# Splitting the last output tile of the final batch into two column pieces through matmul, scaling, residual add and store

A Trainium2 kernel in raw Bass, reviewed for correctness before it was run.

## The reference

~~~python
import numpy as np
import jax
import jax.numpy as jnp
def _softmax(x, axis=-1):
    return jax.nn.softmax(x, axis=axis)
def _gelu(x):
    return jax.nn.gelu(x, approximate=True)
def _silu(x):
    return jax.nn.silu(x)
def _sigmoid(x):
    return jax.nn.sigmoid(x)
def _layernorm(x, axis=-1, eps=1e-05):
    m = jnp.mean(x, axis=axis, keepdims=True)
    v = jnp.var(x, axis=axis, keepdims=True)
    return (x - m) / jnp.sqrt(v + eps)
def _scatter_add(tgt, idx, src, axis=0):
    return tgt.at[idx].add(src)
def _segment_sum(src, seg, n):
    return jax.ops.segment_sum(src, seg, n)
kernel_name = 'mk_xattn_seq_d1_seqx_r2_f7251e'
def setup_inputs(seed: int=0):
    np.random.seed(seed)
    _w = jnp.asarray
    def _rec_inputs():
        import jax
        import jax.numpy as jnp
        _rk = jax.random.key(seed)
        x = -0.000125 + 0.9999 * jax.random.normal(jax.random.fold_in(_rk, 1), (8, 512, 1024), jnp.float32)
        _lenS = 512 - jax.random.randint(jax.random.fold_in(_rk, 7), (8,), 0, max(1, 512 // 4) + 1, jnp.int32)
        _lenS2 = 512 - jax.random.randint(jax.random.fold_in(_rk, 8), (8,), 0, max(1, 512 // 4) + 1, jnp.int32)
        _ctx_2048P = jax.random.normal(jax.random.fold_in(_rk, 11), (8, 16, 1024), jnp.float32)
        _ctx_2048c = jax.random.dirichlet(jax.random.fold_in(_rk, 511), 0.3 * jnp.ones((16,), jnp.float32), (8, 512))
        _ctx_2048t = jnp.einsum('bsk,bkd->bsd', _ctx_2048c, _ctx_2048P)
        _ctx_2048t = _ctx_2048t * jax.lax.rsqrt(jnp.mean(jnp.square(_ctx_2048t)) + 1e-12) * 0.953939
        ctx_2048 = -1.52775e-05 + 0.999936 * (_ctx_2048t + 0.3 * jax.random.normal(jax.random.fold_in(_rk, 611), (8, 512, 1024), jnp.float32))
        return (x, ctx_2048)
    x, ctx_2048 = _rec_inputs()
    def _L0_xattn_setup():
        import jax, jax.numpy as jnp
        import numpy as np
        B, C, CI, N = (16, 512, 256, 1024)
        EPS = 1e-05
        def _conv1x1(w, b, x):
            return jnp.einsum('oc,bcn->bon', w, x) + b[None, :, None]
        key = jax.random.key(seed)
        ks = jax.random.split(key, 14)
        s = 0.02
        return {'x': jax.random.normal(ks[0], (B, C, N), jnp.float32), 'x_2': jax.random.normal(ks[1], (B, C, N), jnp.float32), 'theta_w': jax.random.normal(ks[2], (CI, C), jnp.float32) * s, 'theta_b': jax.random.normal(ks[3], (CI,), jnp.float32) * s, 'phi_w': jax.random.normal(ks[4], (CI, C), jnp.float32) * s, 'phi_b': jax.random.normal(ks[5], (CI,), jnp.float32) * s, 'g_w': jax.random.normal(ks[6], (CI, C), jnp.float32) * s, 'g_b': jax.random.normal(ks[7], (CI,), jnp.float32) * s, 'w_w': jax.random.normal(ks[8], (C, CI), jnp.float32) * s, 'w_b': jax.random.normal(ks[9], (C,), jnp.float32) * s, 'bn_gamma': jax.random.normal(ks[10], (C,), jnp.float32), 'bn_beta': jax.random.normal(ks[11], (C,), jnp.float32), 'bn_mean': jax.random.normal(ks[12], (C,), jnp.float32), 'bn_var': jax.random.uniform(ks[13], (C,), jnp.float32, 0.5, 1.5)}
    _L0_xattn_all = _L0_xattn_setup()
    _L0_xattn_in = {k: v for k, v in _L0_xattn_all.items() if k in ('theta_w', 'theta_b', 'phi_w', 'phi_b', 'g_w', 'g_b', 'w_w', 'w_b', 'bn_gamma', 'bn_beta', 'bn_mean', 'bn_var')}
    del _L0_xattn_all
    return {'x': x, 'ctx_2048': ctx_2048, 'L0_xattn_theta_w': _L0_xattn_in['theta_w'], 'L0_xattn_theta_b': _L0_xattn_in['theta_b'], 'L0_xattn_phi_w': _L0_xattn_in['phi_w'], 'L0_xattn_phi_b': _L0_xattn_in['phi_b'], 'L0_xattn_g_w': _L0_xattn_in['g_w'], 'L0_xattn_g_b': _L0_xattn_in['g_b'], 'L0_xattn_w_w': _L0_xattn_in['w_w'], 'L0_xattn_w_b': _L0_xattn_in['w_b'], 'L0_xattn_bn_gamma': _L0_xattn_in['bn_gamma'], 'L0_xattn_bn_beta': _L0_xattn_in['bn_beta'], 'L0_xattn_bn_mean': _L0_xattn_in['bn_mean'], 'L0_xattn_bn_var': _L0_xattn_in['bn_var']}
def reference(x, ctx_2048, L0_xattn_theta_w, L0_xattn_theta_b, L0_xattn_phi_w, L0_xattn_phi_b, L0_xattn_g_w, L0_xattn_g_b, L0_xattn_w_w, L0_xattn_w_b, L0_xattn_bn_gamma, L0_xattn_bn_beta, L0_xattn_bn_mean, L0_xattn_bn_var):
    import jax
    import jax.numpy as jnp
    def _L0_xattn_ref(x, x_2, theta_w, theta_b, phi_w, phi_b, g_w, g_b, w_w, w_b, bn_gamma, bn_beta, bn_mean, bn_var):
        import jax, jax.numpy as jnp
        import numpy as np
        B, C, CI, N = (16, 512, 256, 1024)
        EPS = 1e-05
        def _conv1x1(w, b, x):
            return jnp.einsum('oc,bcn->bon', w, x) + b[None, :, None]
        g_x = _conv1x1(g_w, g_b, x_2).transpose(0, 2, 1)
        theta_x = _conv1x1(theta_w, theta_b, x).transpose(0, 2, 1)
        phi_x = _conv1x1(phi_w, phi_b, x_2)
        W = jnp.einsum('bnc,bcm->bnm', theta_x, phi_x) / phi_x.shape[-1]
        y = jnp.einsum('bnm,bmc->bnc', W, g_x).transpose(0, 2, 1)
        wy = _conv1x1(w_w, w_b, y)
        inv_std = jax.lax.rsqrt(bn_var + EPS)
        wy = bn_gamma[None, :, None] * (wy - bn_mean[None, :, None]) * inv_std[None, :, None] + bn_beta[None, :, None]
        return wy + x
    x = _L0_xattn_ref(x, ctx_2048, L0_xattn_theta_w, L0_xattn_theta_b, L0_xattn_phi_w, L0_xattn_phi_b, L0_xattn_g_w, L0_xattn_g_b, L0_xattn_w_w, L0_xattn_w_b, L0_xattn_bn_gamma, L0_xattn_bn_beta, L0_xattn_bn_mean, L0_xattn_bn_var)
    return x
_drawn_inputs = setup_inputs
def setup_inputs(seed=0):
    import zlib
    import numpy as np
    out = dict(_drawn_inputs(seed))
    spreads = {}
    factors = {'L0_xattn_theta_b': 8.0, 'L0_xattn_phi_b': 8.0, 'L0_xattn_g_b': 8.0, 'L0_xattn_w_b': 4.83}
    for name, (base, spread) in spreads.items():
        noise = np.random.default_rng([zlib.crc32(name.encode()), seed]).standard_normal(out[name].shape)
        drawn = base * np.exp(spread * noise) if base else spread * noise
        out[name] = jnp.asarray(drawn.astype(out[name].dtype))
    for name, factor in factors.items():
        out[name] = (out[name] * factor).astype(out[name].dtype)
    return out
~~~

## The kernel before

This version passed the check below.

~~~python
from contextlib import ExitStack
import concourse.bass as bass
from concourse import mybir
P = 128
BANKS = 8
BANK = 512
def xattn(nc, x, ctx_in, theta_wT, phi_wT, g_w, w_wT, columns, rows, out):
    f32 = mybir.dt.float32
    f32r = mybir.dt.float32r
    ALU = mybir.AluOpType
    ACT = mybir.ActivationFunctionType
    B, C, N = x.shape
    CI = theta_wT.shape[1]
    CB, IB, NB = C // P, CI // P, N // P
    NH = N // BANK
    Q = 32
    QUARTERS = P // Q
    NQ = N // QUARTERS
    EPS = 1e-5
    SLOTS = 4
    OUTS = CB * NH
    FOLD_STEPS = 2 * QUARTERS + 1
    BW = P + 2
    RING = 3
    V_BANK = BANKS - CB
    WARM_UP = 8
    THETA_B, PHI_B, G_B = 0, IB, 2 * IB
    W_B, MEAN, BETA, GAMMA, VAR = (3 * IB + n * CB for n in range(5))
    COLS = columns.shape[1]
    TASKS = (["S0", "S1", "S2", "S3", "theta0", "mirror0", "mirror1", "theta1"]
             + ["T0", "T1", "T2", "T3", "L0", "L1", "theta2", "theta3"] + [f"out{n}" for n in range(OUTS)])
    PER_BATCH = len(TASKS)
    def done(b, task):
        return PER_BATCH * b + BANKS + TASKS.index(task) + 1
    def half_of(n):
        return n // (2 * NH) * 2 + n % 2, n // 2 % NH
    def reusable(b, task):
        return done(b, task) - BANKS
    S_BLOCKS = [slice(0, 3), slice(1, 4), slice(2, 4), slice(0, 4, 3)]
    WHOLE = [(slice(1, 3), slice(1, 3)), (slice(2, 4), slice(1, 3)), (slice(3, 4), slice(1, 2)), (slice(0, 1), slice(0, 1))]
    MIRRORS = [[(0, 1), (0, 2), (1, 2)], [(1, 3), (2, 3), (3, 0)]]
    with ExitStack() as ctx:
        def sb(name, shape, dt=f32):
            return ctx.enter_context(nc.sbuf_tensor(name, shape, dt))
        def sem(name):
            return ctx.enter_context(nc.semaphore(name))
        Z = sb("Z", [P, C // Q, NQ])
        X = sb("X", [P, CB, N])
        XH, XL = sb("XH", [P, CB, N], f32r), sb("XL", [P, CB, N], f32r)
        ZTH, ZTL = sb("ZTH", [P, NB, CB, BW], f32r), sb("ZTL", [P, NB, CB, BW], f32r)
        ring = sb("ring", [P, RING, C])
        full = sb("full", [P, CB, CB, P])
        SH, SL = sb("SH", [P, CB, CB, P], f32r), sb("SL", [P, CB, CB, P], f32r)
        thH, thL = sb("thH", [P, IB, N], f32r), sb("thL", [P, IB, N], f32r)
        TH, TL = sb("TH", [P, CB, CI], f32r), sb("TL", [P, CB, CI], f32r)
        LH, LL = sb("LH", [P, IB, C], f32r), sb("LL", [P, IB, C], f32r)
        stage = sb("stage", [P, SLOTS, BANK])
        phiT = sb("phiT", [P, CB, CI])
        phiTH, phiTL = sb("phiTH", [P, CB, CI], f32r), sb("phiTL", [P, CB, CI], f32r)
        thetaTH, thetaTL = sb("thetaTH", [P, CB, CI], f32r), sb("thetaTL", [P, CB, CI], f32r)
        VH, VL = sb("VH", [P, CB, C], f32r), sb("VL", [P, CB, C], f32r)
        cols = sb("cols", [P, COLS])
        phi_b_row = sb("phi_b_row", [P, CI])
        h_row = sb("h_row", [P, C])
        ident = sb("ident", [P, P])
        ones = sb("ones", [P, P])
        zsum = sb("zsum", [P, CB])
        phi_sum_parts = sb("phi_sum_parts", [P, CI])
        quarter_sums = sb("quarter_sums", [P, CI // Q])
        phi_b_folded = sb("phi_b_folded", [Q, CI // Q])
        phi_sum = sb("phi_sum", [P, IB])
        shift = sb("shift", [P, CB])
        scale = sb("scale", [P, CB])
        full_rows = full[:, :, :, :].rearrange("p a b c -> p a (b c)")
        T_full = full_rows[:, 0:2, :].rearrange("p a (b i) -> p (a b) i", i=CI)
        L_full = full_rows[:, 2:4, :]
        phi_sum_turned = full_rows[:, CB - 1, P:P + CI]
        folded = phi_sum_parts[0:Q, 0:QUARTERS * CI // Q].rearrange("q (a g) -> q a g", a=QUARTERS)
        newton = phi_sum_parts[:, 0:3 * CB].rearrange("p (n j) -> p n j", j=CB)
        gw_raw, wwT_raw = stage[:, 0:IB, :], stage[:, IB:2 * IB, :]
        h_parts = full_rows[:, 0:IB, :]
        thetaT_raw = full_rows[:, 2:4, :].rearrange("p a (b i) -> p (a b) i", i=CI)
        bank = [ctx.enter_context(nc.psum_tensor(f"bank{i}", [P, BANK], f32)) for i in range(BANKS)]
        def bank_of(task):
            return bank[TASKS.index(task) % BANKS]
        params_loaded, thetaT_loaded, phiT_loaded = sem("params_loaded"), sem("thetaT_loaded"), sem("phiT_loaded")
        slot_moved = [sem(f"slot_moved{i}") for i in range(SLOTS)]
        z_loaded = [sem(f"z_loaded{a}") for a in range(QUARTERS)]
        x_loaded = [sem(f"x_loaded{j}") for j in range(CB)]
        ident_zeroed, ident_made, ones_made = sem("ident_zeroed"), sem("ident_made"), sem("ones_made")
        var_ready, rooted, chained = sem("var_ready"), sem("rooted"), sem("chained")
        scales_made, h_parts_step = sem("scales_made"), sem("h_parts_step")
        z_half_loaded = [sem(f"z_half_loaded{a}") for a in range(QUARTERS)]
        scaled = sem("scaled")
        v_rounded, w_rounded = sem("v_rounded"), sem("w_rounded")
        theta_w_split, phi_w_split = sem("theta_w_split"), sem("phi_w_split")
        filled, drained = sem("filled"), sem("drained")
        zt_made, zt_rounded, zt_split = sem("zt_made"), sem("zt_rounded"), sem("zt_split")
        x_rounded, x_split = sem("x_rounded"), sem("x_split")
        s_rounded, mirror_rounded, theta_rounded = sem("s_rounded"), sem("mirror_rounded"), sem("theta_rounded")
        parts_step, turned, quarters_summed = sem("parts_step"), sem("turned"), sem("quarters_summed")
        fold_step = sem("fold_step")
        t_rounded, t_split, l_rounded, l_split = sem("t_rounded"), sem("t_split"), sem("l_rounded"), sem("l_split")
        PARTS = ((0, 0), (0, 1), (1, 0))
        ZT, XX, SS, THETA, TT, LX = (ZTH, ZTL), (XH, XL), (SH, SL), (thH, thL), (TH, TL), (LH, LL)
        THETA_W, PHI_W, VV = (thetaTH, thetaTL), (phiTH, phiTL), (VH, VL)
        def ring_blocks(n):
            return ring[:, n % RING, :].rearrange("p (a c) -> p a c", c=P)
        def s_row(t, i):
            return t[:, i, S_BLOCKS[i], :]
        def s_bank(i):
            n = len(range(CB)[S_BLOCKS[i]])
            return bank_of(f"S{i}")[:, 0:n * BW].rearrange("p (a c) -> p a c", c=BW)
        def mirrored(t, n):
            bk = bank_of(f"mirror{n}")[:, 0:3 * P].rearrange("p (a c) -> p a c", c=P)
            if n == 0:
                return (t[:, 1:3, 0, :], bk[:, 0:2, :]), (t[:, 2, 1, :], bk[:, 2, :])
            return (t[:, 3, 1:3, :], bk[:, 0:2, :]), (t[:, 0, 3, :], bk[:, 2, :])
        block = ctx.enter_context(nc.Block())
        @block.sync
        def _(sp):
            def load_z(b):
                for a in range(QUARTERS):
                    sp.dma_start(Z[a * Q:(a + 1) * Q, :, :],
                                 ctx_in[b, :, a * NQ:(a + 1) * NQ].rearrange("(g q) n -> q g n", q=Q)
                                 ).then_inc(z_loaded[a], 16)
            def load_x(b, j):
                sp.dma_start(X[:, j, :], x[b, j * P:(j + 1) * P, :]).then_inc(x_loaded[j], 16)
            def store(b, n):
                j, h = half_of(n)
                sp.dma_start(out[b, j * P:(j + 1) * P, h * BANK:(h + 1) * BANK],
                             stage[:, n % SLOTS, :]).then_inc(slot_moved[n % SLOTS], 16)
            def load_weights_of_v(m):
                sp.dma_start(gw_raw[:, m, :], g_w[m * P:(m + 1) * P, :]).then_inc(slot_moved[m], 16)
                sp.dma_start(wwT_raw[:, m, :], w_wT[m * P:(m + 1) * P, :]).then_inc(slot_moved[IB + m], 16)
            def load_first_z(half, loaded):
                for a in range(QUARTERS):
                    at = half * NQ // 2
                    sp.dma_start(Z[a * Q:(a + 1) * Q, :, at:at + NQ // 2],
                                 ctx_in[0, :, a * NQ + at:a * NQ + at + NQ // 2].rearrange("(g q) n -> q g n", q=Q)
                                 ).then_inc(loaded[a], 16)
            load_weights_of_v(0)
            sp.dma_start(cols[:, :], columns).then_inc(params_loaded, 16)
            load_first_z(0, z_half_loaded)
            load_weights_of_v(1)
            load_first_z(1, z_loaded)
            sp.dma_start(thetaT_raw, theta_wT.rearrange("(a p) i -> p a i", p=P)).then_inc(thetaT_loaded, 16)
            load_x(0, 0)
            load_x(0, 1)
            sp.dma_start(phiT[:, :, :], phi_wT.rearrange("(a p) i -> p a i", p=P)).then_inc(phiT_loaded, 16)
            sp.dma_start(phi_b_row[:, :], rows.to_broadcast([P, CI])).then_inc(phiT_loaded, 16)
            load_x(0, 2)
            load_x(0, 3)
            with sp.Fori(0, B - 1) as b:
                sp.wait_ge(zt_made, NB * b + NB)
                load_z(b + 1)
                for n in range(OUTS):
                    sp.wait_ge(drained, done(b, f"out{n}"))
                    store(b, n)
                    j, h = half_of(n)
                    if h == NH - 1:
                        load_x(b + 1, j)
            for n in range(OUTS):
                sp.wait_ge(drained, done(B - 1, f"out{n}"))
                store(B - 1, n)
            for i in range(SLOTS):
                sp.wait_ge(slot_moved[i], 16 * (1 + B * OUTS // SLOTS))
        @block.gpsimd
        def _(pool):
            nc.gpsimd.memset(ident[:, :], 0.0).then_inc(ident_zeroed, 1)
            nc.gpsimd.memset(ones[:, :], 1.0).then_inc(ones_made, 1)
            pool.wait_ge(ident_zeroed, 1)
            nc.gpsimd.affine_select(out=ident[:, :], in_=ident[:, :], compare_op=ALU.not_equal, fill=1.0, base=0,
                                    pattern=[[-1, P]], channel_multiplier=1).then_inc(ident_made, 1)
            pool.wait_ge(params_loaded, 16)
            for m in range(IB):
                pool.wait_ge(slot_moved[IB + m], 16)
                nc.gpsimd.tensor_scalar(h_parts[:, m, :], wwT_raw[:, m, :], cols[:, G_B + m:G_B + m + 1], None,
                                        ALU.mult).then_inc(h_parts_step, 1)
            pool.wait_ge(h_parts_step, IB)
            nc.gpsimd.tensor_tensor(h_parts[:, 0, :], h_parts[:, 0, :], h_parts[:, 1, :],
                                    ALU.add).then_inc(h_parts_step, 1)
            for n, (lowest, raw, high, split) in enumerate(((thetaTL, thetaT_raw, thetaTH, theta_w_split),
                                                            (phiTL, phiT, phiTH, phi_w_split))):
                pool.wait_ge(w_rounded, n + 1)
                nc.gpsimd.tensor_tensor(lowest[:, :, :], raw[:, :, :], high[:, :, :].bitcast(f32),
                                        ALU.subtract).then_inc(split, 1)
            by_block = phi_b_folded[:, :].rearrange("q (m s) -> q m s", s=QUARTERS)
            pool.wait_ge(phi_w_split, 1)
            for s in range(QUARTERS):
                if s > 0:
                    pool.wait_ge(fold_step, s)
                nc.gpsimd.tensor_scalar(by_block[:, :, s], cols[s * Q:(s + 1) * Q, PHI_B:PHI_B + IB], float(N), None,
                                        ALU.mult).then_inc(fold_step, 1)
            def fold(b):
                pool.wait_ge(quarters_summed, b + 1)
                for a in range(QUARTERS):
                    pool.wait_ge(fold_step, FOLD_STEPS * b + QUARTERS + a)
                    if a == 0:
                        nc.gpsimd.tensor_tensor(folded[:, a, :], quarter_sums[0:Q, :], phi_b_folded[:, :],
                                                ALU.add).then_inc(fold_step, 1)
                    else:
                        nc.gpsimd.tensor_tensor(folded[:, a, :], quarter_sums[a * Q:(a + 1) * Q, :],
                                                ones[a * Q:(a + 1) * Q, 0:CI // Q], ALU.mult).then_inc(fold_step, 1)
                pool.wait_ge(fold_step, FOLD_STEPS * b + 2 * QUARTERS)
                nc.gpsimd.tensor_tensor(folded[:, 0:2, :], folded[:, 0:2, :], folded[:, 2:4, :],
                                        ALU.add).then_inc(fold_step, 1)
                pair = folded[:, 0:2, :].rearrange("q a (m s) -> q a m s", s=QUARTERS)
                for s in range(QUARTERS):
                    pool.wait_ge(fold_step, FOLD_STEPS * b + 2 * QUARTERS + 1 + s)
                    nc.gpsimd.tensor_tensor(phi_sum[s * Q:(s + 1) * Q, :], pair[:, 0, :, s], pair[:, 1, :, s],
                                            ALU.add).then_inc(fold_step, 1)
            with pool.Fori(0, B) as b:
                fold(b)
        @block.scalar
        def _(act):
            def round_zt(b, n):
                act.wait_ge(zt_made, NB * b + n + 1)
                nc.scalar.copy(ZTH[:, n, :, 0:P], ring_blocks(n)).then_inc(zt_rounded, 1)
            def round_x(b, j):
                act.wait_ge(x_loaded[j], 16 * b + 16)
                nc.scalar.copy(XH[:, j, :], X[:, j, :]).then_inc(x_rounded, 1)
            def round_s(b, i):
                act.wait_ge(filled, done(b, f"S{i}"))
                blocks, at = WHOLE[i]
                nc.scalar.copy(zsum[:, i:i + 1], s_bank(i)[:, 0, P:P + 1])
                nc.scalar.copy(full[:, i, blocks, :], s_bank(i)[:, at, 0:P])
                nc.scalar.copy(s_row(SH, i), s_bank(i)[:, :, 0:P]).then_inc(s_rounded, 1)
            def round_theta(b, n):
                m, h = n % IB, n // IB
                act.wait_ge(filled, done(b, f"theta{n}"))
                nc.scalar.activation(thH[:, m, h * BANK:(h + 1) * BANK], bank_of(f"theta{n}")[:, :],
                                     ACT.Identity, bias=cols[:, THETA_B + m:THETA_B + m + 1]).then_inc(theta_rounded, 1)
            def round_mirror(b, n):
                act.wait_ge(filled, done(b, f"mirror{n}"))
                for place, made in mirrored(SH, n):
                    last = nc.scalar.copy(place, made)
                last.then_inc(mirror_rounded, 1)
            def round_t(b, i):
                act.wait_ge(drained, done(b, f"T{i}"))
                nc.scalar.copy(TH[:, i, :], T_full[:, i, :]).then_inc(t_rounded, 1)
            def round_l(b, m):
                act.wait_ge(drained, done(b, f"L{m}"))
                nc.scalar.copy(LH[:, m, :], L_full[:, m, :]).then_inc(l_rounded, 1)
            def scale_out(b, n):
                j, _ = half_of(n)
                act.wait_ge(filled, done(b, f"out{n}"))
                act.wait_ge(slot_moved[n % SLOTS], 16 * (OUTS // SLOTS) * b + 16 * (n // SLOTS + 1))
                nc.scalar.activation(stage[:, n % SLOTS, :], bank_of(f"out{n}")[:, :], ACT.Identity,
                                     bias=shift[:, j:j + 1], scale=scale[:, j:j + 1]).then_inc(scaled, 1)
            def batch(b, last):
                def round_next_zt(n):
                    if not last:
                        round_zt(b + 1, n)
                round_s(b, 0)
                round_x(b, 0)
                round_x(b, 1)
                round_s(b, 1)
                round_x(b, 2)
                round_x(b, 3)
                round_s(b, 2)
                round_s(b, 3)
                round_next_zt(0)
                round_next_zt(1)
                round_theta(b, 0)
                round_mirror(b, 0)
                round_mirror(b, 1)
                round_theta(b, 1)
                for i in range(CB):
                    round_t(b, i)
                    if i < CB - 1:
                        round_next_zt(2 + i)
                round_next_zt(5)
                round_next_zt(6)
                round_next_zt(7)
                round_l(b, 0)
                round_l(b, 1)
                round_theta(b, 2)
                round_theta(b, 3)
                for n in range(OUTS):
                    scale_out(b, n)
            act.wait_ge(var_ready, 1)
            nc.scalar.activation(newton[:, 1, :], newton[:, 0, :], ACT.Sqrt).then_inc(rooted, 1)
            for n in range(NB):
                round_zt(0, n)
            act.wait_ge(filled, BANKS)
            nc.scalar.copy(h_row[:, :], bank[V_BANK - 1][:, :]).then_inc(drained, 1)
            act.wait_ge(thetaT_loaded, 16)
            nc.scalar.copy(thetaTH[:, :, :], thetaT_raw).then_inc(w_rounded, 1)
            act.wait_ge(phiT_loaded, 32)
            nc.scalar.copy(phiTH[:, :, :], phiT[:, :, :]).then_inc(w_rounded, 1)
            for i in range(CB):
                nc.scalar.copy(VH[:, i, :], bank[V_BANK + i][:, :]).then_inc(v_rounded, 1)
            act.wait_ge(theta_w_split, 1)
            act.wait_ge(scales_made, 1)
            with act.Fori(0, B - 1) as b:
                batch(b, False)
            batch(B - 1, True)
        @block.vector
        def _(dve):
            links = [0]
            def link(instruction):
                links[0] += 1
                instruction.then_inc(chained, 1)
                dve.wait_ge(chained, links[0])
            def low(dst, whole, high):
                return nc.vector.tensor_tensor(dst, whole, high.bitcast(f32), ALU.subtract)
            def make_zt(b, n, first=False):
                if not first:
                    dve.wait_ge(zt_split, NB * b + n - RING + 1)
                nc.vector.transpose(ring[:, n % RING, :].rearrange("p (g q) -> p g q", q=Q),
                                    Z[:, :, n * Q:(n + 1) * Q]).then_inc(zt_made, 1)
            def split_zt(b, n):
                dve.wait_ge(zt_rounded, NB * b + n + 1)
                low(ZTL[:, n, :, 0:P], ring_blocks(n), ZTH[:, n, :, 0:P]).then_inc(zt_split, 1)
            def split_x(b, j):
                dve.wait_ge(x_rounded, CB * b + j + 1)
                low(XL[:, j, :], X[:, j, :], XH[:, j, :]).then_inc(x_split, 1)
            def split_s(b, i):
                dve.wait_ge(s_rounded, CB * b + i + 1)
                low(s_row(SL, i), s_bank(i)[:, :, 0:P], s_row(SH, i)).then_inc(drained, 1)
            def sum_phi(b, j):
                if j == 0:
                    nc.vector.tensor_scalar(phi_sum_parts[:, :], phiT[:, 0, :], zsum[:, 0:1], None,
                                            ALU.mult).then_inc(parts_step, 1)
                    return
                dve.wait_ge(parts_step, CB * b + j)
                nc.vector.scalar_tensor_tensor(out=phi_sum_parts[:, :], in0=phiT[:, j, :], scalar=zsum[:, j:j + 1],
                                               in1=phi_sum_parts[:, :], op0=ALU.mult,
                                               op1=ALU.add).then_inc(parts_step, 1)
            def turn_phi_sum(b):
                dve.wait_ge(parts_step, CB * b + CB)
                nc.vector.transpose(phi_sum_turned, phi_sum_parts[:, :]).then_inc(turned, 1)
            def sum_quarters(b):
                dve.wait_ge(turned, b + 1)
                nc.vector.tensor_reduce(quarter_sums[:, :], phi_sum_turned.rearrange("p (g q) -> p g q", q=Q),
                                        mybir.AxisListType.X, ALU.add).then_inc(quarters_summed, 1)
            def split_theta(b, n):
                m, h = n % IB, n // IB
                part = slice(h * BANK, (h + 1) * BANK)
                dve.wait_ge(theta_rounded, IB * NH * b + n + 1)
                nc.vector.scalar_tensor_tensor(out=thL[:, m, part], in0=bank_of(f"theta{n}")[:, :],
                                               scalar=cols[:, THETA_B + m:THETA_B + m + 1],
                                               in1=thH[:, m, part].bitcast(f32),
                                               op0=ALU.add, op1=ALU.subtract).then_inc(drained, 1)
            def split_mirror(b, n):
                dve.wait_ge(mirror_rounded, 2 * b + n + 1)
                for (place, made), (high, _) in zip(mirrored(SL, n), mirrored(SH, n)):
                    last = low(place, made, high)
                last.then_inc(drained, 1)
            def whole_t(b, i):
                dve.wait_ge(filled, done(b, f"T{i}"))
                nc.vector.scalar_tensor_tensor(out=T_full[:, i, :], in0=phi_b_row[:, :], scalar=zsum[:, i:i + 1],
                                               in1=bank_of(f"T{i}")[:, 0:CI],
                                               op0=ALU.mult, op1=ALU.add).then_inc(drained, 1)
            def split_t(b, i):
                dve.wait_ge(t_rounded, CB * b + i + 1)
                low(TL[:, i, :], T_full[:, i, :], TH[:, i, :]).then_inc(t_split, 1)
            def whole_l(b, m):
                dve.wait_ge(filled, done(b, f"L{m}"))
                nc.vector.scalar_tensor_tensor(out=L_full[:, m, :], in0=h_row[:, :], scalar=phi_sum[:, m:m + 1],
                                               in1=bank_of(f"L{m}")[:, :],
                                               op0=ALU.mult, op1=ALU.add).then_inc(drained, 1)
            def split_l(b, m):
                dve.wait_ge(l_rounded, IB * b + m + 1)
                low(LL[:, m, :], L_full[:, m, :], LH[:, m, :]).then_inc(l_split, 1)
            def add_up(b, n):
                j, h = half_of(n)
                dve.wait_ge(scaled, OUTS * b + n + 1)
                nc.vector.tensor_tensor(stage[:, n % SLOTS, :], stage[:, n % SLOTS, :],
                                        X[:, j, h * BANK:(h + 1) * BANK], ALU.add).then_inc(drained, 1)
            def batch(b, last):
                def make_next_zt(n):
                    if last:
                        return
                    if n == 0:
                        for a in range(QUARTERS):
                            dve.wait_ge(z_loaded[a], 16 * b + 32)
                    make_zt(b + 1, n)
                def split_next_zt(n):
                    if not last:
                        split_zt(b + 1, n)
                split_s(b, 0)
                sum_phi(b, 0)
                split_x(b, 0)
                split_x(b, 1)
                split_s(b, 1)
                sum_phi(b, 1)
                split_x(b, 2)
                split_x(b, 3)
                split_s(b, 2)
                sum_phi(b, 2)
                split_s(b, 3)
                sum_phi(b, 3)
                make_next_zt(0)
                make_next_zt(1)
                split_theta(b, 0)
                split_mirror(b, 0)
                split_mirror(b, 1)
                turn_phi_sum(b)
                split_next_zt(0)
                sum_quarters(b)
                split_next_zt(1)
                split_theta(b, 1)
                whole_t(b, 0)
                make_next_zt(2)
                split_t(b, 0)
                whole_t(b, 1)
                make_next_zt(3)
                split_t(b, 1)
                whole_t(b, 2)
                split_next_zt(2)
                make_next_zt(4)
                split_t(b, 2)
                whole_t(b, 3)
                split_t(b, 3)
                for n in (5, 6, 7):
                    split_next_zt(n - 2)
                    make_next_zt(n)
                dve.wait_ge(fold_step, FOLD_STEPS * b + QUARTERS + FOLD_STEPS)
                whole_l(b, 0)
                whole_l(b, 1)
                split_l(b, 0)
                split_l(b, 1)
                split_next_zt(6)
                split_next_zt(7)
                split_theta(b, 2)
                split_theta(b, 3)
                for n in range(OUTS):
                    add_up(b, n)
            dve.wait_ge(params_loaded, 16)
            v, root, r = (newton[:, n, :] for n in range(3))
            nc.vector.tensor_scalar(v, cols[:, VAR:VAR + CB], EPS, None, ALU.add).then_inc(var_ready, 1)
            for t, value in ((ZTH, 1.0), (ZTL, 0.0)):
                nc.vector.memset(t[:, :, :, P:BW].bitcast(f32), value)
            dve.wait_ge(rooted, 1)
            link(nc.vector.reciprocal(r, root))
            link(nc.vector.tensor_tensor(root, r, r, ALU.mult))
            link(nc.vector.tensor_tensor(root, root, v, ALU.mult))
            link(nc.vector.tensor_scalar(root, root, -0.5, 1.5, ALU.mult, ALU.add))
            link(nc.vector.tensor_tensor(r, r, root, ALU.mult))
            link(nc.vector.tensor_tensor(r, r, cols[:, GAMMA:GAMMA + CB], ALU.mult))
            link(nc.vector.tensor_tensor(shift[:, :], cols[:, W_B:W_B + CB], cols[:, MEAN:MEAN + CB], ALU.subtract))
            link(nc.vector.tensor_tensor(shift[:, :], shift[:, :], r, ALU.mult))
            link(nc.vector.tensor_tensor(shift[:, :], shift[:, :], cols[:, BETA:BETA + CB], ALU.add))
            nc.vector.tensor_scalar(scale[:, :], r, 1.0 / N, None, ALU.mult).then_inc(scales_made, 1)
            for n in range(NB + 1):
                if n < NB:
                    for a in range(QUARTERS):
                        if n == 0:
                            dve.wait_ge(z_half_loaded[a], 16)
                        if n == NB // 2:
                            dve.wait_ge(z_loaded[a], 16)
                    make_zt(0, n, first=n < RING)
                if n > 0:
                    split_zt(0, n - 1)
            for i in range(CB):
                if i == 0:
                    dve.wait_ge(drained, V_BANK)
                dve.wait_ge(v_rounded, i + 1)
                low(VL[:, i, :], bank[V_BANK + i][:, :], VH[:, i, :]).then_inc(drained, 1)
            with dve.Fori(0, B - 1) as b:
                batch(b, False)
            batch(B - 1, True)
        @block.tensor
        def _(pe):
            def product(dst, blocks, wait=None):
                for n, (stationary, moving) in enumerate(blocks):
                    if wait:
                        wait(n)
                    for q, (s, m) in enumerate(PARTS):
                        last = nc.tensor.matmul(dst, stationary(s), moving(m), start=(n == 0 and q == 0),
                                                stop=(n == len(blocks) - 1 and q == len(PARTS) - 1))
                return last
            def gram(b, i):
                pe.wait_ge(drained, reusable(b, f"S{i}"))
                for n in range(NB):
                    if i == 0:
                        pe.wait_ge(zt_split, NB * b + n + 1)
                    for q, (s, m) in enumerate(PARTS):
                        mm = nc.tensor.matmul(s_bank(i), ZT[s][:, n, i, 0:P], ZT[m][:, n, S_BLOCKS[i], :],
                                              start=(n == 0 and q == 0), stop=(n == NB - 1 and q == 2))
                mm.then_inc(filled, 1)
            def theta(b, n):
                m, h = n % IB, n // IB
                pe.wait_ge(drained, reusable(b, f"theta{n}"))
                def x_block_split(j):
                    pe.wait_ge(x_split, CB * b + j + 1)
                product(bank_of(f"theta{n}")[:, :],
                        [(lambda s, j=j: THETA_W[s][:, j, m * P:(m + 1) * P],
                          lambda q, j=j: XX[q][:, j, h * BANK:(h + 1) * BANK]) for j in range(CB)],
                        wait=x_block_split if n == 0 else None).then_inc(filled, 1)
            def mirror(b, n):
                pe.wait_ge(drained, reusable(b, f"mirror{n}"))
                pe.wait_ge(drained, done(b, f"S{MIRRORS[n][-1][0]}"))
                for q, (i, j) in enumerate(MIRRORS[n]):
                    mm = nc.tensor.transpose(bank_of(f"mirror{n}")[:, q * P:(q + 1) * P],
                                             full[:, i, j, :], ident[:, :])
                mm.then_inc(filled, 1)
            def batch(b):
                for i in range(CB):
                    gram(b, i)
                pe.wait_ge(theta_w_split, 1)
                theta(b, 0)
                mirror(b, 0)
                mirror(b, 1)
                theta(b, 1)
                pe.wait_ge(phi_w_split, 1)
                for i in range(CB):
                    if i < 2:
                        pe.wait_ge(drained, done(b, f"mirror{i}"))
                    mm = product(bank_of(f"T{i}")[:, 0:CI],
                                 [(lambda s, j=j: SS[s][:, j, i, :],
                                   lambda q, j=j: PHI_W[q][:, j, :]) for j in range(CB)])
                    mm.then_inc(filled, 1)
                pe.wait_ge(drained, reusable(b, "L1"))
                for j in range(CB):
                    pe.wait_ge(t_split, CB * b + j + 1)
                    for m in range(IB):
                        for q, (s, v) in enumerate(PARTS):
                            mm = nc.tensor.matmul(bank_of(f"L{m}")[:, :], TT[s][:, j, m * P:(m + 1) * P],
                                                  VV[v][:, j, :], start=(j == 0 and q == 0), stop=(j == CB - 1 and q == 2))
                        if j == CB - 1:
                            mm.then_inc(filled, 1)
                theta(b, 2)
                theta(b, 3)
                for n in range(OUTS):
                    pe.wait_ge(drained, reusable(b, f"out{n}"))
                    if n == 0:
                        pe.wait_ge(l_split, IB * b + IB)
                    if n == 2:
                        pe.wait_ge(drained, done(b, "theta3"))
                    j, h = half_of(n)
                    product(bank_of(f"out{n}")[:, :],
                            [(lambda s, m=m: LX[s][:, m, j * P:(j + 1) * P],
                              lambda q, m=m: THETA[q][:, m, h * BANK:(h + 1) * BANK]) for m in range(IB)]).then_inc(filled, 1)
            pe.wait_ge(ones_made, 1)
            for n in range(WARM_UP):
                mm = nc.tensor.matmul(bank[0][:, 0:P], ones[:, :], ones[:, :], start=True, stop=True)
            mm.then_inc(drained, V_BANK - 1)
            for m in range(IB):
                pe.wait_ge(slot_moved[m], 16)
                pe.wait_ge(slot_moved[IB + m], 16)
                for i in range(CB):
                    mm = nc.tensor.matmul(bank[V_BANK + i][:, :], gw_raw[:, m, i * P:(i + 1) * P], wwT_raw[:, m, :],
                                          start=(m == 0), stop=(m == IB - 1))
                    if m == IB - 1:
                        mm.then_inc(filled, 1)
            pe.wait_ge(h_parts_step, IB + 1)
            nc.tensor.matmul(bank[V_BANK - 1][:, :], ones[:, :], h_parts[:, 0, :], start=True, stop=True
                             ).then_inc(filled, V_BANK)
            pe.wait_ge(ident_made, 1)
            with pe.Fori(0, B - 1) as b:
                batch(b)
            batch(B - 1)
def kernel(**inputs):
    import numpy as np
    import concourse.bacc as bacc
    from concourse.bass_utils import run_bass_kernel_spmd
    def of(name):
        return np.ascontiguousarray(inputs[name])
    def blocks(name):
        return of(f"L0_xattn_{name}").reshape(-1, P).T
    x = of("x")
    columns = np.concatenate([blocks(n) for n in
                              ("theta_b", "phi_b", "g_b", "w_b", "bn_mean", "bn_beta", "bn_gamma", "bn_var")], axis=1)
    rows = of("L0_xattn_phi_b")[None, :]
    arrays = {
        "x": x,
        "ctx": of("ctx_2048"),
        "theta_wT": np.ascontiguousarray(of("L0_xattn_theta_w").T),
        "phi_wT": np.ascontiguousarray(of("L0_xattn_phi_w").T),
        "g_w": of("L0_xattn_g_w"),
        "w_wT": np.ascontiguousarray(of("L0_xattn_w_w").T),
        "columns": np.ascontiguousarray(columns),
        "rows": np.ascontiguousarray(rows),
    }
    nc = bacc.Bacc("TRN2", target_bir_lowering=False, num_devices=1)
    args = [nc.dram_tensor(f"{name}_dram", a.shape, mybir.dt.from_np(a.dtype), kind="ExternalInput").ap()
            for name, a in arrays.items()]
    args.append(nc.dram_tensor("out_dram", x.shape, mybir.dt.from_np(x.dtype), kind="ExternalOutput").ap())
    xattn(nc, *args)
    r = run_bass_kernel_spmd(nc, [{f"{name}_dram": a for name, a in arrays.items()}], core_ids=[0])
    return r.results[0]["out_dram"]
~~~

## The change

The change shortens the tail of the kernel. In the unrolled final batch, the last output tile is cut into two 256-column pieces, so that ScalarE, VectorE and the store can work on the first piece while TensorE still computes the second. A helper `pieces(b, n)` gives the column slices. TensorE, ScalarE, VectorE and SP loop over them and count one extra step on `filled`, `scaled`, `drained` and the slot's DMA semaphore.

~~~diff
--- before.py
+++ after.py
@@ -33,8 +33,11 @@
     def done(b, task):
         return PER_BATCH * b + BANKS + TASKS.index(task) + 1
     def half_of(n):
         return n // (2 * NH) * 2 + n % 2, n // 2 % NH
+    def pieces(b, n):
+        cuts = 2 if isinstance(b, int) and n == OUTS - 1 else 1
+        return [slice(k * BANK // cuts, (k + 1) * BANK // cuts) for k in range(cuts)]
     def reusable(b, task):
         return done(b, task) - BANKS
     S_BLOCKS = [slice(0, 3), slice(1, 4), slice(2, 4), slice(0, 4, 3)]
     WHOLE = [(slice(1, 3), slice(1, 3)), (slice(2, 4), slice(1, 3)), (slice(3, 4), slice(1, 2)), (slice(0, 1), slice(0, 1))]
@@ -127,10 +130,12 @@
             def load_x(b, j):
                 sp.dma_start(X[:, j, :], x[b, j * P:(j + 1) * P, :]).then_inc(x_loaded[j], 16)
             def store(b, n):
                 j, h = half_of(n)
-                sp.dma_start(out[b, j * P:(j + 1) * P, h * BANK:(h + 1) * BANK],
-                             stage[:, n % SLOTS, :]).then_inc(slot_moved[n % SLOTS], 16)
+                for k, part in enumerate(pieces(b, n)):
+                    sp.wait_ge(drained, done(b, f"out{n}") + k)
+                    sp.dma_start(out[b, j * P:(j + 1) * P, h * BANK + part.start:h * BANK + part.stop],
+                                 stage[:, n % SLOTS, part]).then_inc(slot_moved[n % SLOTS], 16)
             def load_weights_of_v(m):
                 sp.dma_start(gw_raw[:, m, :], g_w[m * P:(m + 1) * P, :]).then_inc(slot_moved[m], 16)
                 sp.dma_start(wwT_raw[:, m, :], w_wT[m * P:(m + 1) * P, :]).then_inc(slot_moved[IB + m], 16)
             def load_first_z(half, loaded):
@@ -154,18 +159,17 @@
             with sp.Fori(0, B - 1) as b:
                 sp.wait_ge(zt_made, NB * b + NB)
                 load_z(b + 1)
                 for n in range(OUTS):
-                    sp.wait_ge(drained, done(b, f"out{n}"))
                     store(b, n)
                     j, h = half_of(n)
                     if h == NH - 1:
                         load_x(b + 1, j)
             for n in range(OUTS):
-                sp.wait_ge(drained, done(B - 1, f"out{n}"))
                 store(B - 1, n)
             for i in range(SLOTS):
-                sp.wait_ge(slot_moved[i], 16 * (1 + B * OUTS // SLOTS))
+                more = len(pieces(B - 1, OUTS - 1)) - 1 if i == (OUTS - 1) % SLOTS else 0
+                sp.wait_ge(slot_moved[i], 16 * (1 + B * OUTS // SLOTS + more))
         @block.gpsimd
         def _(pool):
             nc.gpsimd.memset(ident[:, :], 0.0).then_inc(ident_zeroed, 1)
             nc.gpsimd.memset(ones[:, :], 1.0).then_inc(ones_made, 1)
@@ -243,12 +247,13 @@
                 act.wait_ge(drained, done(b, f"L{m}"))
                 nc.scalar.copy(LH[:, m, :], L_full[:, m, :]).then_inc(l_rounded, 1)
             def scale_out(b, n):
                 j, _ = half_of(n)
-                act.wait_ge(filled, done(b, f"out{n}"))
                 act.wait_ge(slot_moved[n % SLOTS], 16 * (OUTS // SLOTS) * b + 16 * (n // SLOTS + 1))
-                nc.scalar.activation(stage[:, n % SLOTS, :], bank_of(f"out{n}")[:, :], ACT.Identity,
-                                     bias=shift[:, j:j + 1], scale=scale[:, j:j + 1]).then_inc(scaled, 1)
+                for k, part in enumerate(pieces(b, n)):
+                    act.wait_ge(filled, done(b, f"out{n}") + k)
+                    nc.scalar.activation(stage[:, n % SLOTS, part], bank_of(f"out{n}")[:, part], ACT.Identity,
+                                         bias=shift[:, j:j + 1], scale=scale[:, j:j + 1]).then_inc(scaled, 1)
             def batch(b, last):
                 def round_next_zt(n):
                     if not last:
                         round_zt(b + 1, n)
@@ -365,11 +370,13 @@
                 dve.wait_ge(l_rounded, IB * b + m + 1)
                 low(LL[:, m, :], L_full[:, m, :], LH[:, m, :]).then_inc(l_split, 1)
             def add_up(b, n):
                 j, h = half_of(n)
-                dve.wait_ge(scaled, OUTS * b + n + 1)
-                nc.vector.tensor_tensor(stage[:, n % SLOTS, :], stage[:, n % SLOTS, :],
-                                        X[:, j, h * BANK:(h + 1) * BANK], ALU.add).then_inc(drained, 1)
+                for k, part in enumerate(pieces(b, n)):
+                    dve.wait_ge(scaled, OUTS * b + n + 1 + k)
+                    nc.vector.tensor_tensor(stage[:, n % SLOTS, part], stage[:, n % SLOTS, part],
+                                            X[:, j, h * BANK + part.start:h * BANK + part.stop],
+                                            ALU.add).then_inc(drained, 1)
             def batch(b, last):
                 def make_next_zt(n):
                     if last:
                         return
@@ -530,11 +537,13 @@
                         pe.wait_ge(l_split, IB * b + IB)
                     if n == 2:
                         pe.wait_ge(drained, done(b, "theta3"))
                     j, h = half_of(n)
-                    product(bank_of(f"out{n}")[:, :],
-                            [(lambda s, m=m: LX[s][:, m, j * P:(j + 1) * P],
-                              lambda q, m=m: THETA[q][:, m, h * BANK:(h + 1) * BANK]) for m in range(IB)]).then_inc(filled, 1)
+                    for part in pieces(b, n):
+                        product(bank_of(f"out{n}")[:, part],
+                                [(lambda s, m=m: LX[s][:, m, j * P:(j + 1) * P],
+                                  lambda q, m=m: THETA[q][:, m, h * BANK + part.start:h * BANK + part.stop])
+                                 for m in range(IB)]).then_inc(filled, 1)
             pe.wait_ge(ones_made, 1)
             for n in range(WARM_UP):
                 mm = nc.tensor.matmul(bank[0][:, 0:P], ones[:, :], ones[:, :], start=True, stop=True)
             mm.then_inc(drained, V_BANK - 1)
~~~

## The check

The check is the build for the chip, then a run in the instruction-level simulator with its race detector on. The run must end, and the outputs must be finite and agree with the reference within bounds. The ways it can end:

A. it passes
B. a data race: two accesses to the same memory (SBUF, PSUM or DRAM) that nothing orders, a PSUM bank conflict among them
C. a semaphore race: a wait that different increments can meet, or an increment or clear that is not ordered with a wait and can change what the wait sees
D. deadlock or hang: instructions wait on each other for ever, whether the build finds the cycle, the simulator stops, or the run times out
E. NaN or inf turns up in an output or on the way
F. wrong values: finite, but they differ from the reference by more than the check allows
G. a read of memory that was never written or still holds another tile's data, or an access out of bounds
H. the build refuses the kernel: no space, an operand or instruction that the hardware rules do not allow, or a check of the builder such as low-precision accumulation
I. the chip stops the program with an error

## The review, before the run

**When the split applies.** `pieces` gives two cuts only when `isinstance(b, int) and n == OUTS - 1`. Inside each `Fori`, `b` is a loop value and not a Python int, so the loop trips keep one piece. All four engines and the final SP wait reach the split through an integer `B - 1`, so they agree.

**Semaphore counts, b = 7, n = 7.**
- `done(7, "out7")` is 24·7 + 8 + 23 + 1 = 200.
- `filled` starts from 8 and gains 24 per batch, so the pieces end at 200 and 201. ACT waits for `done + k`, which is 200 and then 201.
- `scaled` reaches 64 and 65. DVE waits for `OUTS * b + n + 1 + k`, which is the same.
- `drained` starts from 3 + 1 + 4 = 8 and reaches 200 and 201. SP waits for those. No later wait sees the extra count.
- `slot_moved[3]` gets 1 weight load, 16 ordinary stores and 1 extra, so 18·16 = 288. SP waits for 16·(1 + 16 + 1) = 288. Two stores share this semaphore in flight, but the only remaining wait needs both in full.
- Before ACT rewrites the slot it waits for `slot_moved[3]` ≥ 224 + 32 = 256, which is out3's store.

No hang or ambiguous wait is visible.

**SBUF.** ACT writes `stage[:, 3, part]`, DVE adds into the same part after `scaled`, and SP stores that part after `drained`. The two parts are disjoint bytes. While ACT fills columns 256–511, DVE and the DMA touch only 0–255. `X[:, 3, 512:1024]` has no reload in the last batch. `LX` and `THETA` are only read.

**Shapes and numerics.** `half_of(7)` is (3, 1), so the outputs are columns 512–767 and 768–1023. A 256-column product already occurs for `T`. The second piece starts with `start=True`, which clears written-bits over the bank but not data. The first piece has finished accumulating, so its values survive.

**PSUM, the place of least trust.** out7 has task index 23, so `bank_of("out7")` is bank 7 for both pieces. The PE loop is:

`for part in pieces(b, n): product(bank_of(f"out{n}")[:, part], ...).then_inc(filled, 1)`

The only wait before it is `drained >= reusable(b, "out7")`, which is 192. That frees bank 7 from theta3. Nothing stands between the two products.

When the first product raises `filled` to 200, PE goes straight on to six matmuls into columns 256–511 of bank 7. ACT, released by `filled >= 200`, reads columns 0–255 of the same bank over all 128 partitions. ACT's wait for 201 comes only before its second activation. PE never waits for `scaled` or `drained` between pieces, so the second write and the first read are unordered.

The columns are disjoint, but a PSUM bank is one memory per partition. The Trainium skill's PSUM page says that a TensorE write and a ScalarE read on one bank and quadrant collide even at disjoint columns, and that such accesses must be guarded by bank.

The overlap is also real in time. Six 256-column matmuls at about 107 ns each, if warm at full rate, take roughly 640 ns. The activation takes roughly 400 ns or more and can start soon after the increment. The slot wait for out3's store might delay ACT, but it does not order ACT after PE's second product.

Everywhere else the kernel hands over a whole bank. L0 and L1 fill together, but in separate banks. This is the first place where two engines share a bank without an order. Giving the second piece another drained bank, or waiting for the first read, would remove the conflict.

What remains open is whether the race detector judges PSUM by bank or only by bytes. By bytes alone the kernel would pass.

A 0.21, B 0.73, C 0.02, D 0.01, E 0.00, F 0.01, G 0.01, H 0.01, I 0.00

Forecast: B

## The result

The version failed with a data race.

~~~text
PsumBankConflict: PSUM bank conflict (core 0): Activation READ(bank7) and the earlier PE WRITE(bank7) both use PSUM bank 7, partitions 0-31, and nothing orders them: the earlier instruction is PE instruction #2183 and engine Activation is only synchronized with PE instructions through #2177. Two engines may not access one 2048-byte PSUM bank within the same 32-partition quadrant at the same time, reads included and whether or not their bytes overlap (here partitions 0-127 on PE and 0-127 on Activation): the bank is one single-ported RAM per partition and the hardware does not arbitrate. On trn2 the NEFF runs to completion and NRT reports TRAINIUM_NC_ERROR_TYPE_PSUM_COLLISION (NRT_EXEC_COMPLETED_WITH_ERR, code 1004), a colliding read can return corrupted data and a colliding Activation or DVE write is mostly dropped; measured for every pairing of a PE write, an Activation read or write and a DVE read or write in one block, clean across quadrants and across banks. Order the two with a semaphore wait, or put them on different banks. (neuron-cc's scheduler fences such pairs, in a pass concourse does not run; Tile serializes the accesses to each PSUM bank.)
Prior Instruction I-1671 :  PE Matmult out=[dt.float32@bank7_set+256:[[512, 128], [1, 256]]] in=[dt.float32r@thH_set+1792:[[2048, 128], [1, 256]], dt.float32r@LL_set+896:[[1024, 128], [1, 128]]] start_tensor_calc=False stop_tensor_calc=True tile_size=(128, 128) tile_position=(0, 0)  update:S[filled]++1
Current Instruction I-567 : ACT Activation wait:S[filled]>=200 out=[dt.float32@stage_set+1536:[[2048, 128], [1, 256]]] in=[dt.float32@bank7_set:[[512, 128], [1, 256]], dt.float32@shift_set+3:[[4, 128], [1, 1]], dt.float32@scale_set+3:[[4, 128], [1, 1]], 0] func=ActivationFunctionType.Identity  update:S[scaled]++1
~~~

## The repair

A later version passed the same check. Against the failing version:

~~~diff
--- before.py
+++ after.py
@@ -84,8 +84,8 @@
         h_parts = full_rows[:, 0:IB, :]
         thetaT_raw = full_rows[:, 2:4, :].rearrange("p a (b i) -> p (a b) i", i=CI)
         bank = [ctx.enter_context(nc.psum_tensor(f"bank{i}", [P, BANK], f32)) for i in range(BANKS)]
-        def bank_of(task):
-            return bank[TASKS.index(task) % BANKS]
+        def bank_of(task, k=0):
+            return bank[(TASKS.index(task) + k) % BANKS]
         params_loaded, thetaT_loaded, phiT_loaded = sem("params_loaded"), sem("thetaT_loaded"), sem("phiT_loaded")
         slot_moved = [sem(f"slot_moved{i}") for i in range(SLOTS)]
         z_loaded = [sem(f"z_loaded{a}") for a in range(QUARTERS)]
@@ -251,7 +251,7 @@
                 act.wait_ge(slot_moved[n % SLOTS], 16 * (OUTS // SLOTS) * b + 16 * (n // SLOTS + 1))
                 for k, part in enumerate(pieces(b, n)):
                     act.wait_ge(filled, done(b, f"out{n}") + k)
-                    nc.scalar.activation(stage[:, n % SLOTS, part], bank_of(f"out{n}")[:, part], ACT.Identity,
+                    nc.scalar.activation(stage[:, n % SLOTS, part], bank_of(f"out{n}", k)[:, part], ACT.Identity,
                                          bias=shift[:, j:j + 1], scale=scale[:, j:j + 1]).then_inc(scaled, 1)
             def batch(b, last):
                 def round_next_zt(n):
@@ -532,14 +532,14 @@
                 theta(b, 2)
                 theta(b, 3)
                 for n in range(OUTS):
-                    pe.wait_ge(drained, reusable(b, f"out{n}"))
                     if n == 0:
                         pe.wait_ge(l_split, IB * b + IB)
                     if n == 2:
                         pe.wait_ge(drained, done(b, "theta3"))
                     j, h = half_of(n)
-                    for part in pieces(b, n):
-                        product(bank_of(f"out{n}")[:, part],
+                    for k, part in enumerate(pieces(b, n)):
+                        pe.wait_ge(drained, reusable(b, f"out{n}") + k)
+                        product(bank_of(f"out{n}", k)[:, part],
                                 [(lambda s, m=m: LX[s][:, m, j * P:(j + 1) * P],
                                   lambda q, m=m: THETA[q][:, m, h * BANK + part.start:h * BANK + part.stop])
                                  for m in range(IB)]).then_inc(filled, 1)
~~~

## Which parts matter

Each of these was run through the same check:

- only the part of the repair at lines 87 to 88 (from `def bank_of(task):`) of the failing version: failed with a data race, as before
- only the part of the repair at lines 535 to 535 (from `pe.wait_ge(drained, reusable(b, f"out{n}"))`) of the failing version: failed with a data race, as before
- the repair without its part at lines 254 to 254 (from `nc.scalar.activation(stage[:, n % SLOTS, part], bank_of(f"out{n}")[:, `) of the failing version: passed the check
- the repair without its part at lines 535 to 535 (from `pe.wait_ge(drained, reusable(b, f"out{n}"))`) of the failing version: passed the check
- the repair without its part at lines 541 to 542 (from `for part in pieces(b, n):`) of the failing version: failed with a data race, as before

## Why

**The fault.** In the failing version both pieces of the last tile use one PSUM bank. `bank_of("out7")` has task index 23, and 23 mod 8 is bank 7. The PE loop is:

`for part in pieces(b, n): product(bank_of(f"out{n}")[:, part], ...).then_inc(filled, 1)`

**Order of events, b = 7, n = 7.**
- PE waits once, for `drained` ≥ 192, which is theta3's release of bank 7.
- It runs six matmuls into columns 0–255 and raises `filled` to 200.
- With no wait between, it runs six more into columns 256–511 and raises `filled` to 201.
- ACT's first activation waits for the slot's DMA and, of PE's work, only for `filled` ≥ 200, and then reads columns 0–255 of bank 7.

So ACT's read is ordered after the first product and not against the second.

**The message in these terms.** The PE write goes to `bank7_set+256`, moves `thH_set+1792` and holds `LL_set+896`. The offset 1792 is m = 1 (1024) plus 512 + 256. The offset 896 is m = 1 (512) plus 3·128. With `stop_tensor_calc=True`, this is the last matmul of the second product.

ACT is synchronized through #2177 and the write is #2183. The gap of six equals the six matmuls of one product, which fits #2177 being the matmul that made `filled` 200. The columns do not overlap. The message states that the rule holds per bank and quadrant, "whether or not their bytes overlap".

**The repair.** `bank_of(task, k=0)` and the PE loop at 541–542 send the second piece to (23 + 1) mod 8, which is bank 0. The same loop waits for `drained` ≥ 193, which is `done(7, "out0")`, the release of bank 0's last user. ACT's read of out0 comes before the DVE add that makes that count. PE may then write bank 0 while ACT reads bank 7, so the conflict is removed and not merely hidden, and the engines are still free to overlap.

**What the runs of parts say.**
- Lines 87–88 alone change nothing, since no caller passes `k`. That run still raced.
- Removing the wait at 535 alone still raced.
- Keeping the wait at 535 beside the rest of the repair passed. For k = 0 the loop waits for the same value, so the removal is tidying.
- Without 541–542 the run still failed with a data race. That variant also lacks the wait at 535, so its failure alone does not isolate the bank choice.
- Without line 254 the check passed.

**The last run needs care.** Line 254 is not needed against the race, but the code shows that it is needed for the values. Without it, PE puts the second piece in bank 0 while ACT reads columns 256–511 of bank 7. Those columns still hold theta3's product. The affected output is 128 × 256 elements out of 8 × 512 × 1024, about 0.8 %, and the bank's contents are multiplied by a scale that contains 1/1024 before the residual is added. A pass means that the bounds did not catch this. It does not show that the result was right.

**Not settled.** The bounds of the check are not printed, nor the size of the error in that variant. The set 87–88 with 541–542 alone was not run. A PE wait for ACT's first read, keeping bank 7, would also order the pair, at the cost of overlapping PE's second product with that read (not run).

## On a chip

It could do harm: the Trainium skill's PSUM page measured a TensorE write against a ScalarE read in one bank and quadrant as a collision even at disjoint columns, with error status 1004, and found that colliding readers mostly get wrong data. The harm needs the two accesses to overlap in time, and nothing shown measures whether they would overlap here.

## The review in hindsight

The review was right, on letter and cause. The deciding step was asking what stands between the two products: "The only wait before it is `drained >= reusable(b, "out7")`", followed by the observation that ACT is released at 200 while PE goes on in the same bank. It checked the unit of exclusion as the bank and not the column, and the first of its two proposed cures, another drained bank, is what the repair does.

One sentence went too far: "The overlap is also real in time." It rests on estimated durations. The message names the last matmul of the second product as the earlier instruction, and the review's own note says that ACT may be held by out3's store. The missing order was enough for the forecast. Overlap in time was neither shown nor needed.

## What to carry to other kernels

When one tile is cut into pieces so that a consumer can start early, look at which PSUM bank each piece lands in. Disjoint columns of one bank do not let TensorE write while another engine reads in the same quadrant. Give the later piece a different bank with its own release count, and move producer and consumer to it together. A passing check does not prove that they moved together: here a variant passed whose code reads the second piece from the old bank.
